# Two-layer cross-attention block with expert-mixture and ternary feed-forward layers

A Trainium2 kernel in raw Bass, and a series of changes to it. Each change is traced through the code, then its result is given.

Phase 0 runs once per batch: the tensor engine projects K, V and the first layer's Q, scalar and vector split K and Q into bf16 parts, and sync stores them to DRAM. The main part then walks periods of 16 heads by 4 tiles per layer and batch, with score tiles running six heads ahead of the exponentials, while output projection, router, experts and the ternary feed-forward network run as extra steps between tiles. Each engine executes the same step list through `program` and keeps only the steps named in its own table. Semaphores carry every order between engines, and the `Count` object turns step counts into wait values. PSUM work outside attention rotates over banks of `psX`, six in phase 0 and two afterwards.

## The inputs

The reference program's inputs, by name, type and shape:

~~~text
x: float32 [4, 512, 256]
ctx_1024: float32 [4, 512, 256]
g_xattn: float32 [2]
g_ffn: float32 [2]
L0_xattn_Wq: float32 [256, 256]
L0_xattn_bq: float32 [256]
L0_xattn_Wk: float32 [256, 256]
L0_xattn_bk: float32 [256]
L0_xattn_Wv: float32 [256, 256]
L0_xattn_bv: float32 [256]
L0_xattn_Wo: float32 [256, 256]
L0_xattn_bo: float32 [256]
L0_ffn_router_w: float32 [8, 256]
L0_ffn_router_b: float32 [8]
L0_ffn_expert_weights: float32 [8, 256, 256]
L1_xattn_Wq: float32 [256, 256]
L1_xattn_bq: float32 [256]
L1_xattn_Wk: float32 [256, 256]
L1_xattn_bk: float32 [256]
L1_xattn_Wv: float32 [256, 256]
L1_xattn_bv: float32 [256]
L1_xattn_Wo: float32 [256, 256]
L1_xattn_bo: float32 [256]
L1_ffn_w1: float32 [1024, 256]
L1_ffn_w2: float32 [256, 1024]
~~~

## The kernel

This version passes the check below. Parts that the changes do not touch are left out, as marked.

~~~python
from contextlib import ExitStack
import concourse.bass as bass
from concourse import mybir
F32 = mybir.dt.float32
BF16 = mybir.dt.bfloat16
U32 = mybir.dt.uint32
ALU = mybir.AluOpType
ACT = mybir.ActivationFunctionType
AX = mybir.AxisListType
RADD = bass.bass_isa.ReduceOp.add
P = 128
B, S, D = 4, 512, 256
H, DH = 16, 16
L = 2
NP = L * B
NT = S // P
NC = D // P
NE = 8
HID = 4 * D
GH = 4
NG = H // GH
SLOTS = 6
KR = DH * SLOTS
MP = 3
LEAD = 6
RING = 4
LN_EPS = 1e-5
MOE_EPS = 1e-10
Q_EPS = 1e-5
MAGIC = 12582912.0
SCALE = DH ** -0.5
RT_BEFORE = (0, 3, 6, 10, 14, 19, 25)
RT_OPS = 30
class Count:
    def __init__(self):
        self.n, self.i, self.per = {}, None, {}
# ... lines 37 to 43 left out
    def index(self, kind, add=0):
        v, d = self.n.get(kind, 0) + add, self.per.get(kind, 0)
        return v if self.i is None or d == 0 else self.i * d + v
    def turn(self, kind):
        return self.n.get(kind, 0) % 2
    def add(self, kind, k=1):
        self.n[kind] = self.n.get(kind, 0) + k
def phase0_steps():
    out = [("LOAD0", ())]
    for l in range(L):
        for c in range(NC):
            out.append(("SPLIT", ("K", l, c, 2 * l + c)))
        if l == 0:
            out.append(("STATS", (0,)))
        for k in range(NT // 2):
            out.append(("VV", (l, k)))
        out.append(("VST", (l,)))
        if l == 0:
            out.append(("LN", (0,)))
    for c in range(NC):
        out.append(("XT", (c,)))
    for c in range(NC):
        out.append(("SPLIT", ("Q", 0, c, 4 + c)))
    return out
def post0_steps():
    at = [[] for _ in range(H * NT)]
    at[0] += [("XLOAD", (0,))]
    for c in range(NC):
        at[7 + c] += [("OT", (c,))]
        at[17 + c] += [("XT", (c,))]
        at[61] += [("XT", (c,))]
        at[62 + c] += [("SPLIT", ("Q", 1, c, 6 + c))]
    for k in range(NT // 2):
        at[10 + 2 * k] += [("OP", (0, k))]
    at[13] += [("STATS", (1,))]
    at[15] += [("LN", (1,))]
    at[20] += [("RT", ())]
    for k in range(len(RT_BEFORE)):
        at[21 + k] += [("RV", (k,))]
    for n in range(NT * NE // 2):
        at[28 + 2 * n] += [("ME", (n // (NE // 2), n % (NE // 2)))]
    at[58] += [("XSTORE", (0,)), ("STATS", (1,))]
    at[60] += [("LN", (1,))]
    return at
# ... lines 88 to 104 left out
def period_steps(first, last, post):
    out = [("PERIOD", ())]
    for u in range(H):
        lead = not last or u + LEAD < H
        pv = u % GH == 0 and not (first and u == 0)
        for k in range(NT):
            out.append(("TILE", (u, k, lead, pv)))
            if u % GH == 0 and k == NT - 1:
                if pv:
                    out.append(("OE", ()))
                if u > 0 and not last:
                    out += [("RELOADQK", (u // GH - 1, 1)), ("RELOADV", (u // GH - 1, 1))]
                if u == 0 and not first:
                    out += [("RELOADQK", (NG - 1, 0)), ("RELOADV", (NG - 1, 0))]
            if u % GH == 1 and k == 1 and not (first and u == 1):
                out.append(("NT", ((u // GH - 1) % NG,)))
            if (u + LEAD) % GH == GH - 1 and lead and k == NT - 1:
                out.append(("M", ()))
            if (u + LEAD) % GH == 0 and k == 3 and (not last or u + LEAD <= H):
                out.append(("MT", (((u + LEAD) // GH - 1) % NG,)))
            if first and k == 0:
                out.append(("TERNARY", (u,)))
            out += post[u * NT + k] if post else []
    return out
def adds(kind, args):
# ... lines 130 to 137 left out
    return [(kind, 1)]
def walk(steps, ops, n):
    for kind, args in steps:
        if kind in ops:
            ops[kind](*args)
        for k, v in adds(kind, args):
            n.add(k, v)
def loop(eng, times, steps, ops, n):
    n.per = {}
    for kind, args in steps:
        for k, v in adds(kind, args):
            n.per[k] = n.per.get(k, 0) + v
    with eng.Fori(0, times) as i:
        n.i = i
        walk(steps, ops, n)
    for k, v in n.per.items():
        n.add(k, v * (times - 1))
    n.i, n.per = None, {}
def program(eng, ops, n):
    ops.get("INIT", lambda: None)()
    walk(phase0_steps(), ops, n)
    walk([("RELOADQK", (g, 0)) for g in range(NG)], ops, n)
    ops.get("PREP", lambda: None)()
    loop(eng, B - 1, phase0_steps(), ops, n)
    ops.get("PHASE0_END", lambda: None)()
    walk([("RELOADV", (g, 0)) for g in range(NG)], ops, n)
    for u in range(LEAD):
        walk([("LEAD", (u, k)) for k in range(NT)], ops, n)
        walk([("M", ())] if u == GH - 1 else [("MT", (0,))] if u == GH else [], ops, n)
    walk(period_steps(True, False, None), ops, n)
    loop(eng, B - 1, period_steps(False, False, post0_steps()), ops, n)
    walk(period_steps(False, False, post0_steps()), ops, n)
    loop(eng, B - 2, period_steps(False, False, post1_steps()), ops, n)
    walk(period_steps(False, True, post1_steps()), ops, n)
    walk([("PERIOD", ())] + [("LASTPV", (k,)) for k in range(NT)] + [("OE", ()), ("NT", (NG - 1,))], ops, n)
    walk([s for steps in post1_steps() for s in steps], ops, n)
def build(nc, x, ctxT, g_xattn, g_ffn, Wq, bq, Wk, bk, Wv, bv, Wo, bo, rw, rb, ew, w1, w2, out):
    with ExitStack() as ctx:
        def sb(name, shape, dt=F32):
            return ctx.enter_context(nc.sbuf_tensor(name, shape, dt))
        def ps(name, shape, dt=F32):
            return ctx.enter_context(nc.psum_tensor(name, shape, dt))
        def sem(name):
            return ctx.enter_context(nc.semaphore(name))
        kd = nc.dram_tensor("kd", [NP, NC, P, SLOTS, S], BF16, kind="Internal").ap()
        qd = nc.dram_tensor("qd", [NP, NC, P, SLOTS, S], BF16, kind="Internal").ap()
        vd = nc.dram_tensor("vd", [NP, NT, P, H * 32], F32, kind="Internal").ap()
        x2d = nc.dram_tensor("x2d", [B, S, D], F32, kind="Internal").ap()
# ... lines 186 to 320 left out
        dv = [sem(f"d_v_{g}") for g in range(NG)]
        def apart(eng, sm, v):
            if not isinstance(v, int):
                v = eng.to_reg(v)
                eng.wait_ge(c_pool, 1)
            return sm, v
        N_LATE = 4
        N_VEC = L + 4
        LN_OPS = NT
        ST_OPS = 2 * NT
        XQ_OPS = 11
        HQ_OPS = 6
        block = ctx.enter_context(nc.Block())
        @block.sync
        def _(sp):
            n = Count()
            def init():
                for one in (d_xin, d_xst, *d_p, *d_v, *d_m, *dq, *dk, *dv):
                    sp.sem_inc(one, 1)
                for w, d in ((wk, Wk), (wv, Wv), (wq, Wq)):
                    for l in range(L):
                        sp.dma_start(w[l][:], d[l].rearrange("(c p) o -> p c o", p=P)).then_inc(
                            c_wk if w is wk else c_load, 16)
                sp.wait_ge(d_ctx, 16)
                sp.wait_ge(d_x0, 16)
                for dst, src in ((hh[:, 0:2, :], w1.rearrange("(c p) o -> p c o", p=P)),
                                 (hh[:, 2:4, :].rearrange("p a (b o) -> p (a b) o", o=D),
                                  w2.rearrange("(c p) o -> p c o", p=P)),
                                 *((wo[l][:], Wo[l].rearrange("(c p) o -> p c o", p=P)) for l in range(L)),
                                 *((moe[:, c, :], ew[c * P:(c + 1) * P, :]) for c in range(NC))):
                    sp.dma_start(dst, src).then_inc(c_ffn if dst.tensor is hh[:].tensor else c_late, 16)
            def batch(l):
                return n.index("LOAD0", l * B - 1)
            def split(what, l, c, r):
                sp.wait_ge(*apart(sp, v_split, n("SPLIT", 3, 3)))
                if what == "K" or l == 0:
                    at = (kd if what == "K" else qd)[batch(l)]
                else:
                    at = qd[n.index("XLOAD", B - 1)]
                pr = pbuf[r]
                if what == "Q":
                    sp.dma_start(at[c, :, 0:3, :], pr[:, 0:3, :]).then_inc(d_p[r], 16)
                    sp.dma_start(at[c, :, 3:5, :], pr[:, 0:2, :]).then_inc(d_p[r], 16)
                    sp.dma_start(at[c, :, 5, :], pr[:, 0, :]).then_inc(d_p[r], 16)
                else:
                    sp.dma_start(at[c, :, 0:3, :], pr[:, 0:1, :].to_broadcast([P, 3, S])).then_inc(d_p[r], 16)
                    sp.dma_start(at[c, :, 3:5, :], pr[:, 1:2, :].to_broadcast([P, 2, S])).then_inc(d_p[r], 16)
                    sp.dma_start(at[c, :, 5, :], pr[:, 2, :]).then_inc(d_p[r], 16)
            def vstore(l):
                sp.wait_ge(*apart(sp, v_VV, n("VV")))
                sp.dma_start(vd[batch(l)].rearrange("k p f -> p k f"),
                             vst[l].rearrange("p k h f -> p k (h f)")).then_inc(d_v[l], 16)
            def reload_qk(g, ahead):
                for r in range(8):
                    sp.wait_ge(*apart(sp, d_p[r], n(f"P{r}", 48)))
                p = n.index("PERIOD", ahead - 1) if "PERIOD" in n.n else 0
                sp.wait_ge(*apart(sp, pe_t, n("T", 1, -NT)))
                c, r0 = g // 2, g % 2 * GH * DH
                for stack, dram, sm in ((qs, qd, dq), (ks, kd, dk)):
# ... lines 380 to 382 left out
            def reload_v(g, ahead):
                for l in range(L):
                    sp.wait_ge(*apart(sp, d_v[l], n("VST", 8)))
                p = n.index("PERIOD", ahead - 1) if "PERIOD" in n.n else 0
                sp.wait_ge(*apart(sp, pe_pv, n("PV")))
                sp.dma_start(vg[:, :, g * GH:(g + 1) * GH, :].rearrange("p k h f -> p k (h f)"),
                             vd[p, :, :, g * GH * 32:(g + 1) * GH * 32].rearrange("k p f -> p k f")
                             ).then_inc(dv[g], 16)
            def max_rows(g):
                r = n.turn("MT")
                sp.wait_ge(*apart(sp, a_mt, n("MT", 1, 1)))
                for k in range(MP):
                    sp.dma_start(qs[KR + k:KR + k + 1, g * GH:(g + 1) * GH, :].rearrange("p h (t q) -> p (h t) q", q=P),
                                 mt[k * GH * NT:(k + 1) * GH * NT, r, :]).then_inc(d_m[r], 16)
            def xload(l):
                sp.wait_ge(*apart(sp, p_xb, n("XLOAD")))
                sp.wait_ge(v_ln, B * LN_OPS + 1)
                if l:
                    sp.wait_ge(d_xst, 16 * B + 1)
                b = n.index("XLOAD", -l * B)
                src = x if l == 0 else x2d
                sp.dma_start(xin[:], src[b].rearrange("(t p) d -> p t d", p=P)).then_inc(d_xin, 16)
            def xstore(l):
                b = n.index("XSTORE", -l * B)
                if l == 0:
                    sp.wait_ge(*apart(sp, v_ME, n("ME", 2)))
                    sp.dma_start(x2d[b].rearrange("(t p) d -> p t d", p=P), x1[:]).then_inc(d_xst, 16)
                else:
                    sp.wait_ge(*apart(sp, v_F2, n("F2")))
                    sp.dma_start(out[b].rearrange("(t p) d -> p t d", p=P), x1[:]).then_inc(d_xst, 16)
            program(sp, {"INIT": init, "SPLIT": split, "VST": vstore, "RELOADQK": reload_qk, "RELOADV": reload_v, "MT": max_rows,
                         "XLOAD": xload, "XSTORE": xstore}, n)
            sp.wait_ge(*apart(sp, d_xst, n("XSTORE", 16)))
            for r in range(8):
                sp.wait_ge(*apart(sp, d_p[r], n(f"P{r}", 48)))
            for l in range(L):
                sp.wait_ge(*apart(sp, d_v[l], n("VST", 8)))
        @block.gpsimd
        def _(pool):
            n = Count()
            g = nc.gpsimd
            def init():
                for one in (p_m, p_ln, p_xb):
                    pool.sem_inc(one, 1)
            def constants():
                for k, (dst, v) in enumerate(((identf[:], 0.0), (identb[:], 0.0), (halfs[:], -0.5), (mp[:], 0.0),
                                              (vst[0], 1.0), (vg[:], 1.0))):
                    g.memset(dst, v).then_inc(c_pool, 1)
                pool.wait_ge(c_pool, 6)
                g.iota(iota8[:], pattern=[[1, NE]], base=0, channel_multiplier=0,
                       allow_small_or_imprecise_dtypes=True).then_inc(c_pool, 1)
                pool.wait_ge(c_pool, 7)
                for m in (identf, identb):
                    g.affine_select(out=m[:], in_=m[:], compare_op=ALU.not_equal, fill=1.0, base=0,
                                    pattern=[[-1, P]], channel_multiplier=1).then_inc(c_pool, 1)
            def load0():
                b = n.index("LOAD0")
                pool.wait_ge(*apart(pool, v_ln, n("LN", LN_OPS)))
                pool.dma_start(xin[:], x[b].rearrange("(t p) d -> p t d", p=P)).then_inc(d_x0, 16)
                pool.wait_ge(*apart(pool, pe_VV, n("VV")))
                pool.dma_start(ctxb[:], ctxT[b].rearrange("(c p) t -> p c t", p=P)).then_inc(d_ctx, 16)
                if n.n.get("LOAD0", 0) == 0:
                    constants()
            def ln(src):
                pool.wait_ge(*apart(pool, v_st, n("STATS", ST_OPS, ST_OPS)))
                ve, r0, t0, r1 = (lnw[:, k, :] for k in range(4))
                steps = [lambda: g.tensor_scalar(ve, mv[:, :, 1], LN_EPS, None, ALU.add),
                         lambda: g.tensor_tensor(r0, ve, halfs[:], ALU.pow),
                         lambda: g.tensor_tensor(t0, r0, r0, ALU.mult),
                         lambda: g.tensor_tensor(t0, t0, ve, ALU.mult),
                         lambda: g.tensor_scalar(t0, t0, -0.5, 1.5, ALU.mult, ALU.add),
                         lambda: g.tensor_tensor(r1, r0, t0, ALU.mult)]
                for k, f in enumerate(steps):
                    f().then_inc(p_ln, 1)
                    pool.wait_ge(*apart(pool, p_ln, n("STATS", 6, k + 1)))
                if n.n.get("STATS", 0) == 0:
                    g.memset(ks[KR:KR + MP], -1.0).then_inc(c_ks, 1)
            def prep():
                pool.wait_ge(c_ks, 1)
                pool.wait_ge(c_wabs, 2)
                g.partition_all_reduce(wtot[:], wsum[:], P, RADD).then_inc(c_wsum, 1)
            def ternary(u):
                k, w = u // (H // 2), 2 * 2 * HID // H
                cols = slice(u % (H // 2) * w, u % (H // 2) * w + w)
                raw = hh[:, 2 * k:2 * k + 2, :].rearrange("p a b -> p (a b)")[:, cols]
                flat = (w1q, w2q)[k][:].rearrange("p a b -> p (a b)")[:, cols]
                pool.wait_ge(v_prep, 6)
                if u:
                    pool.wait_ge(c_ternary, 3 * u)
                g.tensor_scalar(flat, raw, wth[:, 2 + k:3 + k], None, ALU.is_lt).then_inc(c_ternary, 1)
                g.tensor_scalar(hr[:, 0:w], raw, wth[:, k:k + 1], None, ALU.is_gt).then_inc(c_ternary, 1)
                pool.wait_ge(c_ternary, 3 * u + 2)
                g.tensor_tensor(flat, hr[:, 0:w], flat, ALU.subtract).then_inc(c_ternary, 1)
            def m():
                r = n.turn("M")
                pool.wait_ge(*apart(pool, v_max, n("M", 4 * GH, 4 * GH)))
                pool.wait_ge(*apart(pool, pe_mt, n("M", 1, -1)))
                w = GH * NT
                p1, p2, p3 = (mp[:, r, k * w:(k + 1) * w] for k in range(MP))
# ... lines 482 to 485 left out
                for k, f in enumerate(steps):
                    f().then_inc(p_m, 1)
                    pool.wait_ge(*apart(pool, p_m, n("M", 4, k + 1)))
            def xb(l):
                pool.wait_ge(*apart(pool, d_xin, n("XLOAD", 16, 16)))
                pool.wait_ge(c_prep, 2)
                pool.wait_ge(*apart(pool, d_xst, n("XSTORE", 16)))
                pool.wait_ge(*apart(pool, v_ln, n("LN", LN_OPS)))
                g.tensor_tensor(x1[:], xin[:], bob[:, l:l + 1, :].to_broadcast([P, NT, D]), ALU.add
                                ).then_inc(p_xb, 1)
            program(pool, {"INIT": init, "LOAD0": load0, "STATS": ln, "PREP": prep, "TERNARY": ternary, "M": m, "XLOAD": xb}, n)
        @block.tensor
        def _(pe):
            n = Count()
            mm = nc.tensor.matmul
            freed = {"VV": (v_VV, 1, 1), "SPLIT": (a_SPLIT, 2, 2), "XT": (a_XT, 1, 1), "OT": (a_OT, 1, 1),
                     "OP": (v_OP, 1, 1), "RT": (v_rt, RT_OPS, 1), "ME": (v_ME, 2, 2), "XB": (a_XB, 1, 1),
                     "F1": (a_F1, 1, 1), "HT": (a_HT, 1, 1), "F2": (v_F2, 1, 1)}
            use = {"k": 0, "banks": 6, "last": []}
            def reset():
                use["k"], use["last"] = 0, [None] * 2
            def bank(kind):
                b = use["k"] % use["banks"]
                if use["last"][b] is not None:
                    k, v = use["last"][b]
                    pe.wait_ge(freed[k][0], v)
                elif b == 0:
                    for k, (sm, per, _) in freed.items():
                        if n.n.get(k, 0) or n.per.get(k, 0):
                            pe.wait_ge(sm, n(k, per))
                use["last"][b] = (kind, n(kind, freed[kind][1], freed[kind][2]))
                use["k"] += 1
                return psX[:, b, :]
            def init():
                for one in (pe_s, pe_t, pe_pv, pe_mt, pe_nt, pe_SPLIT, pe_VV, pe_XT, pe_OT,
                            pe_OP, pe_RT, pe_ME, pe_XB, pe_F1, pe_HT, pe_F2):
                    pe.sem_inc(one, 1)
                pe.wait_ge(c_pool, 9)
                pe.wait_ge(c_wk, 16 * L)
            def load0():
                use["k"] = 0
                use["last"] = [(k, n(k, freed[k][1], -freed[k][1] * (1 - c))) for k in ("VV", "XT", "SPLIT")
                               for c in range(2)]
                pe.wait_ge(d_ctx, n("LOAD0", 16, 15))
            def split(what, l, c, r):
                o = bank("SPLIT")
                if what == "Q":
                    pe.wait_ge(a_XT, n("XT"))
                w, src = (wk[l], ctxb) if what == "K" else (wq[l], xnt)
                for k in range(NC):
                    i = mm(o, w[:, k, c * P:(c + 1) * P], src[:, k, :], start=k == 0, stop=k == NC - 1)
                i.then_inc(pe_SPLIT, 1)
# ... lines 538 to 567 left out
            def pv_tiles(u, k, back):
# ... lines 569 to 573 left out
                for j in range(GH):
                    mm(psO[32 * j:32 * j + 32, :], vg[:, k, g * GH + j, :], pt[:, j, k, :], start=k == 0,
                       stop=k == NT - 1, tile_position=(0, 32 * j)).then_inc(pe_pv, 1)
            def tile(u, k, lead, pv):
                if lead:
                    per = n("PERIOD", 16) if u + LEAD < H else n("PERIOD", 16, 16)
# ... lines 580 to 583 left out
            def m_transpose(g):
                pe.wait_ge(a_mt, n("MT"))
                pe.wait_ge(v_norm, n("NT", 2))
                pe.wait_ge(p_m, n("MT", 4, 4))
                nc.tensor.transpose(psA[:, 0:P // 2].bitcast(BF16), mp[:, n.turn("MT"), :],
                                    identb[:]).then_inc(pe_mt, 1)
            def o_transpose(g):
                pe.wait_ge(a_oe, n("NT", 1, 1))
                pe.wait_ge(a_mt, n("MT"))
                pe.wait_ge(v_norm, n("NT", 2))
                r = n.turn("NT")
                for t in range(NT):
                    i = nc.tensor.transpose(psA[:, t * P:(t + 1) * P], osb[:, r, t * P:(t + 1) * P], identf[:])
                i.then_inc(pe_nt, 1)
            def ot(c):
                o = bank("OT")
                pe.wait_ge(v_norm, n("NT", 2))
                for t in range(NT):
                    i = nc.tensor.transpose(o[:, t * P:(t + 1) * P], on[:, t, c * P:(c + 1) * P], identf[:])
                i.then_inc(pe_OT, 1)
            def op(l, half):
                o = bank("OP")
                pe.wait_ge(a_OT, n("OT"))
                for t in range(2):
                    for k in range(NC):
                        tt = 2 * half + t
                        i = mm(o[:, t * D:(t + 1) * D], ont[:, k, tt * P:(tt + 1) * P], wo[l][:, k, :],
                               start=k == 0, stop=k == NC - 1)
                i.then_inc(pe_OP, 1)
            def router():
                o = bank("RT")
                pe.wait_ge(a_XT, n("XT"))
                for t in range(NT):
                    for k in range(NC):
                        i = mm(o[:, t * NE:(t + 1) * NE], xnt[:, k, t * P:(t + 1) * P], rwt[:, k, :],
                               start=k == 0, stop=k == NC - 1)
                i.then_inc(pe_RT, 1)
            def experts(t, e2):
# ... lines 622 to 625 left out
                i.then_inc(pe_ME, 1)
            def xb():
                o = bank("XB").bitcast(BF16)
                pe.wait_ge(c_ternary, 3 * H)
# ... lines 630 to 647 left out
                i.then_inc(pe_HT, 1)
            def f2(t):
                o = bank("F2")
                pe.wait_ge(a_HT, n("HT"))
                for k in range(HID // P):
                    i = mm(o[:, 0:D], hqt[:, t % 2, k, :], w2q[:, k, :], start=k == 0, stop=k == HID // P - 1)
                i.then_inc(pe_F2, 1)
            def phase0_end():
                pe.wait_ge(c_vec, 16 * N_VEC)
                pe.wait_ge(c_late, 16 * N_LATE)
                pe.wait_ge(c_ks, 1)
                use["banks"] = 2
                pe.wait_ge(a_SPLIT, n("SPLIT", 2))
                pe.wait_ge(a_XT, n("XT"))
                pe.wait_ge(v_VV, n("VV"))
            def lead(u, k):
                s_tile(u, k, 17)
            def last_pv(k):
                pv_tiles(H, k, NT - 1 - k)
# ... lines 667 to 671 left out
        def _(act):
# ... lines 673 to 675 left out
            def bank():
                b = use["k"] % use["banks"]
                use["k"] += 1
                return psX[:, b, :]
            def skip(*_):
                use["k"] += 1
            def reset():
                use["k"] = 0
            def init():
                for one in (a_exp, a_oe, a_mt, a_SPLIT, a_XT, a_OT, a_rexp, a_XB, a_F1, a_HT):
                    act.sem_inc(one, 1)
                def rows(v, w):
                    return v.rearrange("(a n) -> a n", a=1).to_broadcast([P, w])
# ... lines 689 to 699 left out
            def split(what, l, c, b):
                o = bank()
                r = n.turn("SPLIT")
                bias = (bkc if what == "K" else bqc)[:, l, c:c + 1]
                act.wait_ge(pe_SPLIT, n("SPLIT", 1, 1))
                act.wait_ge(v_split, n("SPLIT", 3, -3))
                act.wait_ge(d_p[b], n(f"P{b}", 48))
                a(qf[:, r, :], o, ACT.Identity, bias=bias).then_inc(a_SPLIT, 1)
                a(pbuf[b][:, 0, :], o, ACT.Identity, bias=bias).then_inc(a_SPLIT, 1)
# ... lines 709 to 715 left out
            def ot(c):
                o = bank()
                act.wait_ge(pe_OT, n("OT", 1, 1))
                act.wait_ge(pe_OP, n("OP"))
                a(ont[:, c, :], o, ACT.Copy).then_inc(a_OT, 1)
            def tile(u, k, lead, pv):
                if pv:
                    act.wait_ge(pe_pv, n("PV", 1, GH))
                act.wait_ge(pe_t, n("T", 1, 1))
                a(pt[:, u % GH, k, :], psT[:, k % 2, :], ACT.Exp, scale=SCALE).then_inc(a_exp, 1)
            def oe():
                act.wait_ge(pe_pv, n("OE", 4 * GH, 4 * GH))
                act.wait_ge(pe_nt, n("OE", 1, -1))
                a(osb[:, n.turn("OE"), :], psO[:], ACT.Copy).then_inc(a_oe, 1)
            def mt_(g):
                r = n.turn("MT")
                act.wait_ge(pe_mt, n("MT", 1, 1))
                act.wait_ge(d_m[r], n("MT", 24, -24 * r))
                a(mt[:, r, :], psA[0:MP * GH * NT, 0:P // 2].bitcast(BF16), ACT.Copy).then_inc(a_mt, 1)
            def router(k):
                if k:
                    return
                act.wait_ge(v_rt, n("RT", RT_OPS, 3 - RT_OPS))
                a(rt[:, 2], rt[:, 1], ACT.Exp).then_inc(a_rexp, 1)
            def xb():
                o = bank().bitcast(BF16)
                act.wait_ge(pe_XB, n("XB", 1, 1))
                act.wait_ge(pe_F1, n("F1"))
                a(xit[:].rearrange("p c t -> p (c t)"), o, ACT.Copy).then_inc(a_XB, 1)
            def f1(t, half):
# ... lines 746 to 748 left out
                act.wait_ge(c_ternary, 3 * H)
                a(hh[:, t, half * S:(half + 1) * S], o, ACT.Gelu, scale=am[:, 2, t:t + 1]).then_inc(a_F1, 1)
            def ht(t):
                o = bank().bitcast(BF16)
                act.wait_ge(pe_HT, n("HT", 1, 1))
                act.wait_ge(pe_F2, n("HT", 1, -min(t, 1)))
                a(hqt[:, t % 2].rearrange("p k t -> p (k t)"), o, ACT.Copy).then_inc(a_HT, 1)
            def prep():
                act.wait_ge(c_vec, 16 * N_VEC)
                a(gt[:], gate[:], ACT.Tanh).then_inc(c_gate, 1)
                act.wait_ge(c_ffn, 16 * 2)
                for k in range(2):
                    if k:
                        act.wait_ge(c_wabs, 1)
                    a(hq[:].rearrange("p a b -> p (a b)"), hh[:, 2 * k:2 * k + 2, :].rearrange("p a b -> p (a b)"),
                      ACT.Abs, accum_out=wsum[:, k:k + 1]).then_inc(c_wabs, 1)
                act.wait_ge(c_wabs, 2)
            def phase0_end():
                use["banks"] = 2
                for r in range(6):
                    act.wait_ge(d_p[r], n(f"P{r}", 48))
                act.wait_ge(d_v[0], n("VST", 8))
            program(act, {"INIT": init, "LOAD0": reset, "SPLIT": split, "VV": skip, "XT": xt, "PREP": prep,
                          "PHASE0_END": phase0_end, "PERIOD": reset, "TILE": tile, "OE": oe, "MT": mt_, "OT": ot, "OP": skip, "RT": skip,
                          "RV": router,
                          "ME": skip, "XB": xb, "F1": f1, "HT": ht, "F2": skip}, n)
        @block.vector
        def _(dve):
            n = Count()
            v = nc.vector
            use = {"k": 0, "banks": 6}
            def bank():
                b = use["k"] % use["banks"]
                use["k"] += 1
                return psX[:, b, :]
            def skip(*_):
                use["k"] += 1
            def reset():
                use["k"] = 0
            def init():
                for one in (v_hr, v_prep, v_max, v_norm, v_split, v_VV, v_ln, v_st, v_OP, v_rt,
                            v_ME, v_xq, v_hq, v_F2):
                    dve.sem_inc(one, 1)
                dve.wait_ge(c_bias, 16 * 3 * L)
                dve.wait_ge(c_pool, 9)
            def stats(src):
                xs = x1 if src else xin
                dve.wait_ge(v_ln, n("LN", LN_OPS))
                if src:
                    dve.wait_ge(v_OP, n("OP"))
                    dve.wait_ge(v_ME, n("ME", 2))
                else:
# ... lines 801 to 803 left out
                for t in range(NT):
                    dve.wait_ge(*apart(dve, v_st, n("STATS", ST_OPS, t + 1)))
                    v.bn_aggr(mv[:, t, :], st[:, t, :]).then_inc(v_st, 1)
            def ln(src):
                xs = x1 if src else xin
                dve.wait_ge(v_xq, n("XQ", XQ_OPS))
                dve.wait_ge(p_ln, n("LN", 6, 6))
                dve.wait_ge(pe_XT, n("XT"))
                for t in range(NT):
                    v.tensor_scalar(xn[:, t, :], xs[:, t, :], mv[:, t, 0:1], lnw[:, 3, t:t + 1], ALU.subtract,
                                    ALU.mult).then_inc(v_ln, 1)
            def split(what, l, c, b):
                skip()
                r = n.turn("SPLIT")
                dve.wait_ge(a_SPLIT, n("SPLIT", 2, 2))
                dve.wait_ge(v_split, n("SPLIT", 3))
                v.tensor_tensor(qt[:, r, :], qf[:, r, :], pbuf[b][:, 0, :], ALU.subtract).then_inc(v_split, 1)
                dve.wait_ge(v_split, n("SPLIT", 3, 1))
                v.tensor_copy(pbuf[b][:, 1, :], qt[:, r, :]).then_inc(v_split, 1)
                dve.wait_ge(v_split, n("SPLIT", 3, 2))
                v.tensor_tensor(pbuf[b][:, 2, :], qt[:, r, :], pbuf[b][:, 1, :], ALU.subtract).then_inc(v_split, 1)
            def vv(l, half):
                o = bank()
                dve.wait_ge(pe_VV, n("VV", 1, 1))
                dve.wait_ge(d_v[l], n("VST", 8, -8 * l))
                v.tensor_tensor(vst[l][:, 2 * half:2 * half + 2, :, 0:DH], o.rearrange("p (k h d) -> p k h d", k=2, d=DH),
                                bvb[:, l:l + 1, :].rearrange("p a (h d) -> p a h d", d=DH).to_broadcast([P, 2, H, DH]),
                                ALU.add).then_inc(v_VV, 1)
            def prep():
                dve.wait_ge(c_gate, 1)
                for l in range(L):
                    v.tensor_scalar(bob[:, l, :], bob[:, l, :], gt[:, l:l + 1], None, ALU.mult).then_inc(c_prep, 1)
                dve.wait_ge(c_wsum, 1)
                v.tensor_scalar(wmean[:], wtot[:], 1.0 / (D * HID), Q_EPS, ALU.mult, ALU.max).then_inc(v_prep, 1)
                dve.wait_ge(v_prep, 2)
                v.tensor_scalar(wth[:, 0:2], wmean[:], 0.5, None, ALU.mult).then_inc(v_prep, 1)
                v.tensor_scalar(wth[:, 2:4], wmean[:], -0.5, None, ALU.mult).then_inc(v_prep, 1)
                v.tensor_scalar(dqf[:, 0:1], wmean[:, 0:1], 1.0 / 127.0, None, ALU.mult).then_inc(v_prep, 1)
                v.tensor_scalar(dqf[:, 1:2], wmean[:, 1:2], gt[:, 3:4], 1.0 / 127.0, ALU.mult, ALU.mult).then_inc(v_prep, 1)
                dve.wait_ge(v_prep, 6)
            def phase0_end():
                use["banks"] = 2
            def maxima(u, k):
                w = GH * NT
                r, m = n.n.get("S", 0) // w % 2, n.n.get("S", 0) % w
                if m == 0:
                    dve.wait_ge(p_m, n("M", 4, -4))
                dve.wait_ge(pe_s, n("S", 1, 1))
                v.tensor_reduce(mx[:, r, m:m + 1], psS[:, k % 2, :], AX.X, ALU.max).then_inc(v_max, 1)
            def tile(u, k, lead, pv):
                if lead:
                    maxima(u, k)
            def norm(g):
                dve.wait_ge(pe_nt, n("NT", 1, 1))
                o = psA[:].rearrange("p (t j f) -> p t j f", j=GH, f=32)
# ... lines 859 to 861 left out
                if g == 0:
                    dve.wait_ge(pe_OT, n("OT"))
                v.tensor_tensor(on[:, :, g * GH * DH:(g + 1) * GH * DH].rearrange("p t (j d) -> p t j d", d=DH),
                                o[:, :, :, 0:DH], rinv[:].unsqueeze(3).to_broadcast([P, NT, GH, DH]), ALU.mult
                                ).then_inc(v_norm, 1)
            def op(l, half):
                o = bank()
                dve.wait_ge(pe_OP, n("OP", 1, 1))
                dve.wait_ge(p_xb, n("XLOAD"))
                xs = x1[:, 2 * half:2 * half + 2, :].rearrange("p t d -> p (t d)")
                v.scalar_tensor_tensor(out=xs, in0=o, scalar=gt[:, l:l + 1], in1=xs, op0=ALU.mult, op1=ALU.add
                                       ).then_inc(v_OP, 1)
            def logits():
                use["logits"] = bank()
            def router(step):
                o = use["logits"]
                count = [RT_BEFORE[step]]
                def link(ins, held=True):
                    count[0] += 1
                    ins.then_inc(v_rt, 1)
                    if held:
                        dve.wait_ge(v_rt, n("RT", RT_OPS, count[0] - RT_OPS))
                lg, cent, ex, pr, top, e1, e2 = (rt[:, k] for k in range(7))
                mxl, sm, rs, tw, wr, acc, ra, sc = (rsm[:, k] for k in range(8))
                def bc(m):
                    return m.unsqueeze(2).to_broadcast([P, NT, NE])
                if step == 0:
                    dve.wait_ge(pe_RT, n("RT"))
                    dve.wait_ge(v_ME, n("ME", 2))
                    link(v.tensor_tensor(lg, o[:, 0:NT * NE].rearrange("p (t e) -> p t e", e=NE),
                                         rbb[:].unsqueeze(1).to_broadcast([P, NT, NE]), ALU.add))
                    link(v.tensor_reduce(mxl, lg, AX.X, ALU.max))
                    link(v.tensor_tensor(cent, lg, bc(mxl), ALU.subtract))
                elif step == 1:
                    dve.wait_ge(a_rexp, n("RT"))
                    link(v.tensor_reduce(sm, ex, AX.X, ALU.add))
                    link(v.reciprocal(rs, sm))
                    link(v.tensor_tensor(pr, ex, bc(rs), ALU.mult))
                elif step < 4:
                    dve.wait_ge(*apart(dve, v_rt, n("RT", RT_OPS, count[0] - RT_OPS)))
                    for t in range(NT):
                        if step == 2:
                            link(v.max(top[:, t], pr[:, t]), held=False)
                        else:
                            link(v.max_index(ridx[:, t], top[:, t], pr[:, t]), held=t == NT - 1)
                elif step == 4:
                    link(v.tensor_copy(ridf[:], ridx[:, :, 0:2]))
                    link(v.tensor_tensor(tw, top[:, :, 0], top[:, :, 1], ALU.add))
                    link(v.tensor_scalar(tw, tw, MOE_EPS, None, ALU.add))
                    link(v.reciprocal(wr, tw))
                    link(v.tensor_tensor(rw2[:], top[:, :, 0:2], wr.unsqueeze(2).to_broadcast([P, NT, 2]), ALU.mult))
                elif step == 5:
                    link(v.tensor_tensor(acc, rw2[:, :, 0], rw2[:, :, 1], ALU.add))
                    link(v.tensor_scalar(sc, acc, MOE_EPS, 1.0, ALU.mult, ALU.add))
                    link(v.tensor_scalar(acc, acc, MOE_EPS, None, ALU.max))
                    link(v.reciprocal(ra, acc))
                    link(v.scalar_tensor_tensor(out=ra, in0=ra, scalar=gt[:, 2:3], in1=sc, op0=ALU.mult, op1=ALU.mult))
                    link(v.tensor_tensor(rw2[:], rw2[:], ra.unsqueeze(2).to_broadcast([P, NT, 2]), ALU.mult))
                else:
                    for k, e in enumerate((e1, e2)):
                        io = iota8[:].unsqueeze(1).to_broadcast([P, NT, NE])
                        link(v.tensor_tensor(e, io, ridf[:, :, k:k + 1].to_broadcast([P, NT, NE]), ALU.is_equal))
                        link(v.tensor_tensor(e, e, rw2[:, :, k:k + 1].to_broadcast([P, NT, NE]), ALU.mult))
                    link(v.tensor_tensor(coef[:], e1, e2, ALU.add))
                assert count[0] == (RT_BEFORE + (RT_OPS,))[step + 1], count
# ... lines 927 to 937 left out
                def link(ins, held=True):
                    count[0] += 1
                    ins.then_inc(v_xq, 1)
                    if held:
                        dve.wait_ge(v_xq, n("XQ", XQ_OPS, count[0]))
# ... lines 943 to 958 left out
            def hquant(t):
                count = [0]
                def link(ins):
                    count[0] += 1
                    ins.then_inc(v_hq, 1)
                    dve.wait_ge(v_hq, n("HQ", HQ_OPS, count[0]))
                dve.wait_ge(a_F1, n("F1", 1, 2 * t + 2 - 2 * NT))
                dve.wait_ge(pe_HT, n("HQ", 1, -min(t, 1)))
# ... lines 967 to 972 left out
                link(v.tensor_scalar(inv, inv, 127.0, None, ALU.mult))
                v.tensor_scalar(hr[:], hh[:, t, :], inv, MAGIC, ALU.mult, ALU.add).then_inc(v_hr, 1)
                dve.wait_ge(v_hr, n("HQ", 1, 1))
                link(v.tensor_scalar(hq[:, t % 2, :], hr[:], MAGIC, None, ALU.subtract))
                assert count[0] == HQ_OPS
            def f2(t):
                o = bank()
                dve.wait_ge(pe_F2, n("F2", 1, 1))
                dve.wait_ge(v_ln, n("LN", LN_OPS))
                v.scalar_tensor_tensor(out=x1[:, t, :], in0=o[:, 0:D], scalar=am[:, 3, t:t + 1], in1=x1[:, t, :],
                                       op0=ALU.mult, op1=ALU.add).then_inc(v_F2, 1)
            program(dve, {"INIT": init, "LOAD0": reset, "STATS": stats, "LN": ln, "SPLIT": split, "VV": vv, "XT": skip,
                          "PREP": prep, "PHASE0_END": phase0_end, "LEAD": maxima, "PERIOD": reset, "TILE": tile, "NT": norm, "OT": skip, "OP": op,
                          "RT": logits, "RV": router, "ME": experts, "XQ": xq, "XB": skip, "F1": skip, "HQ": hquant, "HT": skip,
                          "F2": f2}, n)
def kernel(**inputs):
    import numpy as np
    import concourse.bacc as bacc
    from concourse.bass_utils import run_bass_kernel_spmd
    nc = bacc.Bacc("TRN2", target_bir_lowering=False, num_devices=1)
    arrays = {}
    def arg(name, a):
        a = np.ascontiguousarray(a)
        arrays["in_" + name] = a
        return nc.dram_tensor("in_" + name, a.shape, mybir.dt.from_np(a.dtype), kind="ExternalInput").ap()
    def both(key, turn):
        out = []
        for l in range(L):
            a = np.asarray(inputs[f"L{l}_xattn_{key}"])
            if key in ("bq", "bk"):
                a = a.reshape(NC, P)
            out.append(arg(f"{key}{l}", a.T if turn else a))
        return out
    x = arg("x", inputs["x"])
    ctxT = arg("ctxT", np.asarray(inputs["ctx_1024"]).transpose(0, 2, 1))
    gx, gf = arg("g_xattn", inputs["g_xattn"]), arg("g_ffn", inputs["g_ffn"])
    wq, bq, wk, bk = both("Wq", True), both("bq", True), both("Wk", True), both("bk", True)
    wv, bv, wo, bo = both("Wv", True), both("bv", False), both("Wo", True), both("bo", False)
    rw = arg("router_w", np.asarray(inputs["L0_ffn_router_w"]).T)
    rb = arg("router_b", inputs["L0_ffn_router_b"])
    ew = arg("experts", np.asarray(inputs["L0_ffn_expert_weights"]).transpose(1, 0, 2).reshape(D, NE * D))
    w1 = arg("w1", np.asarray(inputs["L1_ffn_w1"]).T)
    w2 = arg("w2", np.asarray(inputs["L1_ffn_w2"]).T)
    out = nc.dram_tensor("out", (B, S, D), F32, kind="ExternalOutput").ap()
    build(nc, x, ctxT, gx, gf, wq, bq, wk, bk, wv, bv, wo, bo, rw, rb, ew, w1, w2, out)
    r = run_bass_kernel_spmd(nc, [arrays], core_ids=[0])
    return r.results[0]["out"]
~~~

## The check

Each version is built for the chip and then run in the instruction-level simulator with its race detector on. The run must end, and the outputs must be finite and agree with the reference within bounds. A version can fail by a data race (a PSUM bank conflict among them), a semaphore race, a deadlock, NaN or inf, wrong values, a read of memory that it has not written, or a refusal by the build. The simulator fills memory that was never written with NaN and refuses most reads of bytes that still belong to an earlier tile.

## Change 1, to the kernel above

~~~diff
--- before.py
+++ after.py
@@ -157,13 +157,12 @@
     ops.get("INIT", lambda: None)()
     walk(phase0_steps(), ops, n)
     walk([("RELOADQK", (g, 0)) for g in range(NG)], ops, n)
-    ops.get("PREP", lambda: None)()
     loop(eng, B - 1, phase0_steps(), ops, n)
-    ops.get("PHASE0_END", lambda: None)()
+    walk([("PHASE0_END", ()), ("WSUM", ())], ops, n)
     walk([("RELOADV", (g, 0)) for g in range(NG)], ops, n)
     for u in range(LEAD):
         walk([("LEAD", (u, k)) for k in range(NT)], ops, n)
-        walk([("M", ())] if u == GH - 1 else [("MT", (0,))] if u == GH else [], ops, n)
+        walk([("M", ())] if u == GH - 1 else [("MT", (0,)), ("SCALES", ())] if u == GH else [], ops, n)
     walk(period_steps(True, False, None), ops, n)
     loop(eng, B - 1, period_steps(False, False, post0_steps()), ops, n)
     walk(period_steps(False, False, post0_steps()), ops, n)
@@ -457,6 +456,7 @@
                     pool.wait_ge(*apart(pool, p_ln, n("STATS", 6, k + 1)))
                 if n.n.get("STATS", 0) == 0:
                     g.memset(ks[KR:KR + MP], -1.0).then_inc(c_ks, 1)
+                    pool.wait_ge(c_ks, 1)
             def prep():
                 pool.wait_ge(c_ks, 1)
                 pool.wait_ge(c_wabs, 2)
@@ -493,7 +493,7 @@
                 pool.wait_ge(*apart(pool, v_ln, n("LN", LN_OPS)))
                 g.tensor_tensor(x1[:], xin[:], bob[:, l:l + 1, :].to_broadcast([P, NT, D]), ALU.add
                                 ).then_inc(p_xb, 1)
-            program(pool, {"INIT": init, "LOAD0": load0, "STATS": ln, "PREP": prep, "TERNARY": ternary, "M": m, "XLOAD": xb}, n)
+            program(pool, {"INIT": init, "LOAD0": load0, "STATS": ln, "WSUM": prep, "TERNARY": ternary, "M": m, "XLOAD": xb}, n)
         @block.tensor
         def _(pe):
             n = Count()
@@ -768,7 +768,7 @@
                 for r in range(6):
                     act.wait_ge(d_p[r], n(f"P{r}", 48))
                 act.wait_ge(d_v[0], n("VST", 8))
-            program(act, {"INIT": init, "LOAD0": reset, "SPLIT": split, "VV": skip, "XT": xt, "PREP": prep,
+            program(act, {"INIT": init, "LOAD0": reset, "SPLIT": split, "VV": skip, "XT": xt, "WSUM": prep,
                           "PHASE0_END": phase0_end, "PERIOD": reset, "TILE": tile, "OE": oe, "MT": mt_, "OT": ot, "OP": skip, "RT": skip,
                           "RV": router,
                           "ME": skip, "XB": xb, "F1": f1, "HT": ht, "F2": skip}, n)
@@ -982,7 +982,7 @@
                 v.scalar_tensor_tensor(out=x1[:, t, :], in0=o[:, 0:D], scalar=am[:, 3, t:t + 1], in1=x1[:, t, :],
                                        op0=ALU.mult, op1=ALU.add).then_inc(v_F2, 1)
             program(dve, {"INIT": init, "LOAD0": reset, "STATS": stats, "LN": ln, "SPLIT": split, "VV": vv, "XT": skip,
-                          "PREP": prep, "PHASE0_END": phase0_end, "LEAD": maxima, "PERIOD": reset, "TILE": tile, "NT": norm, "OT": skip, "OP": op,
+                          "SCALES": prep, "PHASE0_END": phase0_end, "LEAD": maxima, "PERIOD": reset, "TILE": tile, "NT": norm, "OT": skip, "OP": op,
                           "RT": logits, "RV": router, "ME": experts, "XQ": xq, "XB": skip, "F1": skip, "HQ": hquant, "HT": skip,
                           "F2": f2}, n)
 def kernel(**inputs):
~~~

The `prep` work moves out of phase 0: pool and scalar run it as `WSUM` after `PHASE0_END`, vector as `SCALES` among the lead tiles, and pool's `ln` gains a `c_ks` wait. Two things are to be checked: whether `hq` and `hh` overlap no live bytes when the moved `ACT.Abs` runs, and whether the `c_wabs`, `c_wsum`, `v_prep` chain completes without a circular wait.

The two `ACT.Abs` passes read `hh` and write `hq`. Sync's `init` fills `hh`, and scalar waits `act.wait_ge(c_ffn, 16 * 2)`. Pool's `ternary` reads raw weights from `hh` in the first period, so those bytes already carry them across phase 0. Later writers, `f1` on `hh` and `hquant` on `hq`, follow `act.wait_ge(c_ternary, 3 * H)`, and `ternary` waits for `v_prep`, behind both passes. The kernel above already writes `hq` between two batches of phase 0 with no wait on phase 0's stores, and `hquant` writes it in periods that also run the attention tiles, so neither keeps live bytes there.

Scalar raises `c_gate` to 1 and `c_wabs` to 2 without pool's `WSUM` or vector's `SCALES`. Pool then raises `c_wsum`, before its first `M`. Vector reaches `SCALES` after the lead tiles of heads 0 to 4; five increments on `init`'s 1 bring `v_prep` to 6, before `TERNARY`. Every wait points to earlier work.

The first `ln` also fills `ks` partitions 96 to 98 with -1.0. The Trainium skill ("GPSIMD Engine Reference") says consecutive Pool instructions are no barrier between Q7 cores, and that core k works on partitions 16k to 16k + 15. The added `pool.wait_ge(c_ks, 1)` finishes that memset before the next batch, as the wait in pool's `prep` did in the kernel above.

Verdict: it passes the check.

Result: the version passed the check.

## Change 2, on top of change 1

~~~diff
--- before.py
+++ after.py
@@ -159,7 +159,7 @@
     walk([("RELOADQK", (g, 0)) for g in range(NG)], ops, n)
     loop(eng, B - 1, phase0_steps(), ops, n)
     walk([("PHASE0_END", ()), ("WSUM", ())], ops, n)
-    walk([("RELOADV", (g, 0)) for g in range(NG)], ops, n)
+    walk([("RELOADV", (g, 0)) for g in range(NG)] + [("LATE", ())], ops, n)
     for u in range(LEAD):
         walk([("LEAD", (u, k)) for k in range(NT)], ops, n)
         walk([("M", ())] if u == GH - 1 else [("MT", (0,)), ("SCALES", ())] if u == GH else [], ops, n)
@@ -342,12 +342,14 @@
                             c_wk if w is wk else c_load, 16)
                 sp.wait_ge(d_ctx, 16)
                 sp.wait_ge(d_x0, 16)
-                for dst, src in ((hh[:, 0:2, :], w1.rearrange("(c p) o -> p c o", p=P)),
-                                 (hh[:, 2:4, :].rearrange("p a (b o) -> p (a b) o", o=D),
-                                  w2.rearrange("(c p) o -> p c o", p=P)),
-                                 *((wo[l][:], Wo[l].rearrange("(c p) o -> p c o", p=P)) for l in range(L)),
-                                 *((moe[:, c, :], ew[c * P:(c + 1) * P, :]) for c in range(NC))):
-                    sp.dma_start(dst, src).then_inc(c_ffn if dst.tensor is hh[:].tensor else c_late, 16)
+                sp.dma_start(hh[:, 0:2, :], w1.rearrange("(c p) o -> p c o", p=P)).then_inc(c_ffn, 16)
+                sp.dma_start(hh[:, 2:4, :].rearrange("p a (b o) -> p (a b) o", o=D),
+                             w2.rearrange("(c p) o -> p c o", p=P)).then_inc(c_ffn, 16)
+            def late_loads():
+                for l in range(L):
+                    sp.dma_start(wo[l][:], Wo[l].rearrange("(c p) o -> p c o", p=P)).then_inc(c_late, 16)
+                for c in range(NC):
+                    sp.dma_start(moe[:, c, :], ew[c * P:(c + 1) * P, :]).then_inc(c_late, 16)
             def batch(l):
                 return n.index("LOAD0", l * B - 1)
             def split(what, l, c, r):
@@ -409,7 +411,7 @@
                 else:
                     sp.wait_ge(*apart(sp, v_F2, n("F2")))
                     sp.dma_start(out[b].rearrange("(t p) d -> p t d", p=P), x1[:]).then_inc(d_xst, 16)
-            program(sp, {"INIT": init, "SPLIT": split, "VST": vstore, "RELOADQK": reload_qk, "RELOADV": reload_v, "MT": max_rows,
+            program(sp, {"INIT": init, "SPLIT": split, "VST": vstore, "RELOADQK": reload_qk, "RELOADV": reload_v, "LATE": late_loads, "MT": max_rows,
                          "XLOAD": xload, "XSTORE": xstore}, n)
             sp.wait_ge(*apart(sp, d_xst, n("XSTORE", 16)))
             for r in range(8):
@@ -603,6 +605,7 @@
                 i.then_inc(pe_OT, 1)
             def op(l, half):
                 o = bank("OP")
+                pe.wait_ge(c_late, 16 * N_LATE)
                 pe.wait_ge(a_OT, n("OT"))
                 for t in range(2):
                     for k in range(NC):
@@ -654,7 +657,6 @@
                 i.then_inc(pe_F2, 1)
             def phase0_end():
                 pe.wait_ge(c_vec, 16 * N_VEC)
-                pe.wait_ge(c_late, 16 * N_LATE)
                 pe.wait_ge(c_ks, 1)
                 use["banks"] = 2
                 pe.wait_ge(a_SPLIT, n("SPLIT", 2))
~~~

The loads of `wo` and `moe` move from sync's `init` to a `LATE` step after the `RELOADV` walk, and the tensor engine's `c_late` wait moves from `phase0_end` to `op`. Two things are to be checked: whether every matmul reading `wo` or `moe` follows a full `c_late` wait in tensor order, and whether both destinations hold no other live data when `late_loads` issues.

`late_loads` issues two `wo` loads and two `moe` loads, each adding 16 to `c_late`, so the total is 64 = `16 * N_LATE`. The Trainium skill ("DMA: Bandwidth & Descriptors") says only a DMA's full 16 means that its data has landed, and 64 needs all four. `op` waits for 64 before its matmuls on `wo`. `post0_steps` places `OP` at indices 10 and 12 and `ME` from 28 on, so tensor passes that wait before its first `experts` step. Both readers are covered.

In the version it starts from, `init` loads `wo` and `moe` before phase 0 and the matmuls read them after it, so phase 0 leaves those bytes to the weights. Loading later overwrites nothing live.

The new position closes no circle either. Sync reaches `LATE` after `reload_v`, which waits for its own stores on `d_v` and for `pe_pv` before any `PV` has run. The first `OP` belongs to the second period, after all lead tiles, and sync needs nothing from it to issue the loads.

Verdict: it passes the check.

Result: the version passed the check.

## Change 3, to the kernel above

~~~diff
--- before.py
+++ after.py
@@ -654,7 +654,6 @@
                 i.then_inc(pe_F2, 1)
             def phase0_end():
                 pe.wait_ge(c_vec, 16 * N_VEC)
-                pe.wait_ge(c_late, 16 * N_LATE)
                 pe.wait_ge(c_ks, 1)
                 use["banks"] = 2
                 pe.wait_ge(a_SPLIT, n("SPLIT", 2))
~~~

The tensor engine's `phase0_end` no longer waits for `c_late` to reach `16 * N_LATE`, while the loads that raise it stay in sync's `init`. Two things are to be checked: whether the matmuls in `op` are still ordered after the loads of `wo` by some wait, and whether the matmuls in `experts` are likewise ordered after the loads of `moe`.

Sync's `init` issues the `wo` loads before its first `split` stores, on one queue. Each store in `split` spans 128 partitions on both sides, so it uses all 16 DMA engines. The Trainium skill ("DMA: Bandwidth & Descriptors") says that each engine's semaphore increment lands only after every earlier write from that engine. A full count on `d_p[b]`, 3 × 16 = 48 per split beyond `init`'s 1, therefore puts the earlier loads in SBUF.

Scalar's `split` waits `act.wait_ge(d_p[b], n(f"P{b}", 48))` before it refills `pbuf[b]`, so from the second batch on its `a_SPLIT` increments follow those stores. Tensor's `phase0_end` keeps `pe.wait_ge(a_SPLIT, n("SPLIT", 2))`, which covers every batch. The first `OP` comes a period later in tensor's order, so `op` reads landed `wo`.

The `moe` loads close the same `init` loop, also before the first store, so the same increments from all 16 engines follow them. `ME` starts at index 28 of `post0_steps`, after `OP` at 10 and 12. The `a_SPLIT` wait therefore orders `experts` as well.

Verdict: it passes the check.

Result: the version passed the check.

## Change 4, to the kernel above

~~~diff
--- before.py
+++ after.py
@@ -830,9 +830,7 @@
                                 bvb[:, l:l + 1, :].rearrange("p a (h d) -> p a h d", d=DH).to_broadcast([P, 2, H, DH]),
                                 ALU.add).then_inc(v_VV, 1)
             def prep():
-                dve.wait_ge(c_gate, 1)
-                for l in range(L):
-                    v.tensor_scalar(bob[:, l, :], bob[:, l, :], gt[:, l:l + 1], None, ALU.mult).then_inc(c_prep, 1)
+                use["banks"] = 2
                 dve.wait_ge(c_wsum, 1)
                 v.tensor_scalar(wmean[:], wtot[:], 1.0 / (D * HID), Q_EPS, ALU.mult, ALU.max).then_inc(v_prep, 1)
                 dve.wait_ge(v_prep, 2)
@@ -841,8 +839,14 @@
                 v.tensor_scalar(dqf[:, 0:1], wmean[:, 0:1], 1.0 / 127.0, None, ALU.mult).then_inc(v_prep, 1)
                 v.tensor_scalar(dqf[:, 1:2], wmean[:, 1:2], gt[:, 3:4], 1.0 / 127.0, ALU.mult, ALU.mult).then_inc(v_prep, 1)
                 dve.wait_ge(v_prep, 6)
-            def phase0_end():
-                use["banks"] = 2
+                for k, wt in enumerate((w1q, w2q)):
+                    raw = hh[:, 2 * k:2 * k + 2, :].rearrange("p a b -> p (a b)")
+                    flat = wt[:].rearrange("p a b -> p (a b)")
+                    v.tensor_scalar(flat, raw, wth[:, 2 + k:3 + k], None, ALU.is_lt).then_inc(v_prep, 1)
+                    dve.wait_ge(v_prep, 7 + k)
+                    v.scalar_tensor_tensor(out=flat, in0=raw, scalar=wth[:, k:k + 1], in1=flat, op0=ALU.is_gt,
+                                           op1=ALU.subtract).then_inc(c_prep, 1)
+                dve.wait_ge(c_prep, 4)
             def maxima(u, k):
                 w = GH * NT
                 r, m = n.n.get("S", 0) // w % 2, n.n.get("S", 0) % w
@@ -876,11 +880,10 @@
             def router(step):
                 o = use["logits"]
                 count = [RT_BEFORE[step]]
-                def link(ins, held=True):
+                def link(ins):
                     count[0] += 1
                     ins.then_inc(v_rt, 1)
-                    if held:
-                        dve.wait_ge(v_rt, n("RT", RT_OPS, count[0] - RT_OPS))
+                    dve.wait_ge(*apart(dve, v_rt, n("RT", RT_OPS, count[0] - RT_OPS)))
                 lg, cent, ex, pr, top, e1, e2 = (rt[:, k] for k in range(7))
                 mxl, sm, rs, tw, wr, acc, ra, sc = (rsm[:, k] for k in range(8))
                 def bc(m):
@@ -898,12 +901,9 @@
                     link(v.reciprocal(rs, sm))
                     link(v.tensor_tensor(pr, ex, bc(rs), ALU.mult))
                 elif step < 4:
-                    dve.wait_ge(*apart(dve, v_rt, n("RT", RT_OPS, count[0] - RT_OPS)))
-                    for t in range(NT):
-                        if step == 2:
-                            link(v.max(top[:, t], pr[:, t]), held=False)
-                        else:
-                            link(v.max_index(ridx[:, t], top[:, t], pr[:, t]), held=t == NT - 1)
+                    for t in range(2 * step - 4, 2 * step - 2):
+                        link(v.max(top[:, t], pr[:, t]))
+                        link(v.max_index(ridx[:, t], top[:, t], pr[:, t]))
                 elif step == 4:
                     link(v.tensor_copy(ridf[:], ridx[:, :, 0:2]))
                     link(v.tensor_tensor(tw, top[:, :, 0], top[:, :, 1], ALU.add))
@@ -982,7 +982,7 @@
                 v.scalar_tensor_tensor(out=x1[:, t, :], in0=o[:, 0:D], scalar=am[:, 3, t:t + 1], in1=x1[:, t, :],
                                        op0=ALU.mult, op1=ALU.add).then_inc(v_F2, 1)
             program(dve, {"INIT": init, "LOAD0": reset, "STATS": stats, "LN": ln, "SPLIT": split, "VV": vv, "XT": skip,
-                          "PREP": prep, "PHASE0_END": phase0_end, "LEAD": maxima, "PERIOD": reset, "TILE": tile, "NT": norm, "OT": skip, "OP": op,
+                          "PREP": prep, "LEAD": maxima, "PERIOD": reset, "TILE": tile, "NT": norm, "OT": skip, "OP": op,
                           "RT": logits, "RV": router, "ME": experts, "XQ": xq, "XB": skip, "F1": skip, "HQ": hquant, "HT": skip,
                           "F2": f2}, n)
 def kernel(**inputs):
~~~

Vector's `prep` drops the `c_gate` wait and `bob` scaling, takes over setting `use["banks"]` from `phase0_end`, and adds ternary weight code; `router` pairs `max` with `max_index` and waits after each operation. Two things are to be checked: whether vector's `bank` picks the bank the tensor engine wrote throughout the phase 0 loop, and whether `c_prep` can reach the 4 that `prep` waits for.

`program` runs `PREP` after the first batch and before the phase 0 loop. Vector now sets `use["banks"] = 2` there, while tensor and scalar keep 6 until `phase0_end`. In a batch the two K splits take positions 0 and 1, so the first `VV` is position 2: bank 2 under six banks, bank 0 under two. Vector would add the bias to another step's PSUM. This is a real fault, but it lies inside the loop, after `prep`.

`c_prep` used to get two increments from the `bob` loop, which is deleted. The new loop over `(w1q, w2q)` puts `.then_inc(c_prep, 1)` on one operation per weight, again two. `v_prep` reaches 7 and 8, so the inner waits pass. Then `dve.wait_ge(c_prep, 4)` faces a count of 2 with nothing left to add.

Vector stops before the loop, so the bank fault is never met. `v_split` stays at 1 + 6 × 3 = 19 and `v_VV` at 1 + 4 = 5. Scalar and sync wait for more `v_split`, tensor for `v_VV`, and pool's `ln` for `v_st`.

Verdict: it deadlocks.

Result: the version deadlocked.

~~~text
DeadlockException: Deadlock detected!
simulate(): machine quiescent with 6 timeline(s) still parked — deadlock:
  The program has branches, so an instruction said to be still to come may never run.
  Core 0: DVE is stuck at I-6925 (RegisterMove, just after kernel.py:847): c_prep (Sem109) is 2 and must be >= 4. Everything found on this core that adds to it has run; DVE I-6922 (TensorScalarPtr, kernel.py:847) is the last in program order.
  Core 0: PE is stuck at I-1821 (RegisterAlu, just before kernel.py:550): v_VV (Sem148) is 5 and must be >= 6. DVE I-7005 (TensorTensor, kernel.py:829) would add 1, but comes 36 instructions after I-6925, where DVE is stuck; 3 more instructions would add to it.
[cut]
~~~
